# A change to a kernel

A Trainium2 kernel in raw Bass. Each change is traced through the code before it is run; then its result is given, and at the end why.

## The inputs

From the reference program:

~~~python
kernel_name = 'mk_cond_resid_d1_seqx_r4_b29770'
_drawn_inputs = setup_inputs
def setup_inputs(seed: int=0):
    np.random.seed(seed)
    _w = jnp.asarray
    def _rec_inputs():
        import jax
        import jax.numpy as jnp
        _rk = jax.random.key(seed)
        x = -0.000125 + 0.9999 * jax.random.normal(jax.random.fold_in(_rk, 1), (8, 256, 256), jnp.float32)
        _lenS = 256 - jax.random.randint(jax.random.fold_in(_rk, 7), (8,), 0, max(1, 256 // 4) + 1, jnp.int32)
        _lenS2 = 256 - jax.random.randint(jax.random.fold_in(_rk, 8), (8,), 0, max(1, 256 // 4) + 1, jnp.int32)
        cond_1024 = -0.00493535 + 1.00056 * jax.random.normal(jax.random.fold_in(_rk, 11), (8, 256), jnp.float32)
        return (x, cond_1024)
    x, cond_1024 = _rec_inputs()
    def _L0_cond_setup():
        import jax, jax.numpy as jnp
        import numpy as np
        def _lstm(x, h0, Wx, Wh, b):
            H = h0.shape[1]
            xW = jnp.einsum('ntd,dk->ntk', x, Wx) + b
            c0 = jnp.zeros_like(h0)
            def step(carry, xw_t):
                prev_h, prev_c = carry
                a = xw_t + prev_h @ Wh
                i = jax.nn.sigmoid(a[:, :H])
                f = jax.nn.sigmoid(a[:, H:2 * H])
                o = jax.nn.sigmoid(a[:, 2 * H:3 * H])
                g = jnp.tanh(a[:, 3 * H:])
                next_c = f * prev_c + i * g
                next_h = o * jnp.tanh(next_c)
                return ((next_h, next_c), next_h)
            _, hs = jax.lax.scan(step, (h0, c0), jnp.swapaxes(xW, 0, 1))
            return jnp.swapaxes(hs, 0, 1)
        key = jax.random.key(seed)
        k_x, k_h0, k_wx, k_wh = jax.random.split(key, 4)
        N, T, D, H = (64, 128, 256, 256)
        x = jax.random.normal(k_x, (N, T, D), dtype=jnp.float32)
        h0 = jax.random.normal(k_h0, (N, H), dtype=jnp.float32)
        Wx = jax.random.normal(k_wx, (D, 4 * H), dtype=jnp.float32) / jnp.sqrt(jnp.float32(D))
        Wh = jax.random.normal(k_wh, (H, 4 * H), dtype=jnp.float32) / jnp.sqrt(jnp.float32(H))
        b = jnp.zeros((4 * H,), dtype=jnp.float32)
        return {'x': x, 'h0': h0, 'Wx': Wx, 'Wh': Wh, 'b': b}
    _L0_cond_all = _L0_cond_setup()
    _L0_cond_in = {k: v for k, v in _L0_cond_all.items() if k in ('Wx', 'Wh', 'b')}
    del _L0_cond_all
    return {'x': x, 'cond_1024': cond_1024, 'L0_cond_Wx': _L0_cond_in['Wx'], 'L0_cond_Wh': _L0_cond_in['Wh'], 'L0_cond_b': _L0_cond_in['b']}
def setup_inputs(seed=0):
    import zlib
    import numpy as np
    out = dict(_drawn_inputs(seed))
    spreads = {'L0_cond_b': (0.0, 0.1)}
    factors = {'cond_1024': 4.727}
    for name, (base, spread) in spreads.items():
        noise = np.random.default_rng([zlib.crc32(name.encode()), seed]).standard_normal(out[name].shape)
        drawn = base * np.exp(spread * noise) if base else spread * noise
        out[name] = jnp.asarray(drawn.astype(out[name].dtype))
    for name, factor in factors.items():
        out[name] = (out[name] * factor).astype(out[name].dtype)
    return out
~~~

## The kernel

This version passes the check below.

~~~python
from contextlib import ExitStack
import concourse.bass as bass
from concourse import mybir
F32 = mybir.dt.float32
ALU = mybir.AluOpType
ACT = mybir.ActivationFunctionType
def lstm_residual_kernel(nc, x, cond, Wx, Wh, b, out):
    N, T, D = x.shape
    HID = cond.shape[1]
    P = 128
    U = 32
    NA = P // U
    NC = HID // P
    NM = 4 * NC
    I, F, O, G = range(4)
    BLOCK = P // N
    NBLK = T // BLOCK
    BODY = 2
    KEPT = 4
    W = KEPT * N
    LEAD = 4
    FIRST = BLOCK + LEAD
    EACH = U // BLOCK
    NQ = N // EACH
    REST = (T - LEAD) % BLOCK
    BANKS = 6
    STEP = 2 * BANKS * N
    assert D == HID and NC == 2 and T % BLOCK == 0
    PLACE = {(F, 0): 0, (G, 0): 2, (I, 0): 3, (F, 1): 4, (G, 1): 6, (I, 1): 7, (O, 0): 8, (O, 1): 10}
    GAIN = {I: 1.0, F: 1.0, O: 1.0, G: 2.0}
    H_AT = NC * P
    H0_AT = NC * FIRST * N
    B_AT = H0_AT + NC * N
    x_steps = x.rearrange("n t d -> t n d")
    x_squares = x.rearrange("(q e) t (c a j) -> c a e t q j", e=EACH, c=NC, j=U)
    out_squares = out.rearrange("(q e) t (c a j) -> c a e t q j", e=EACH, c=NC, j=U)
    with ExitStack() as ctx:
        def sb(name, shape, dt=F32):
            return ctx.enter_context(nc.sbuf_tensor(name, shape, dt))
        def pb(name):
            return ctx.enter_context(nc.psum_tensor(name, [P, 512], F32))
        def sem(name):
            return ctx.enter_context(nc.semaphore(name))
        wx = sb("wx", [P, NC, 4 * HID])
        wh = sb("wh", [P, NC, 4 * HID])
        wx_piece = [sb(f"wx_piece{s}", [P, P]) for s in range(BODY)]
        b_in = sb("b_in", [NM, P])
        bias = sb("bias", [P, NM])
        ident = sb("ident", [P, P])
        cond_in = sb("cond_in", [N, HID])
        x_first = sb("x_first", [P, D])
        x_lead = sb("x_lead", [LEAD * N, D])
        x_rows = sb("x_rows", [P, D])
        xT_first = sb("xT_first", [P, NC, FIRST * N])
        rows = sb("rows", [P, NBLK + 1, NQ, NC, U])
        xT = sb("xT", [P, NQ, NC, U])
        xT_next = sb("xT_next", [P, NQ, NC, U])
        hist = sb("hist", [P, NQ, NC, EACH, BLOCK])
        hist_last = sb("hist_last", [P, NC, N, REST])
        y_last = sb("y_last", [N * REST, D])
        h_rows = sb("h_rows", [P, NQ, NC, U])
        signal = sb("signal", [1, T])
        xproj_first = sb("xproj_first", [P, FIRST, STEP])
        xproj = [sb(f"xproj{i}", [P, BLOCK, STEP]) for i in range(3)]
        h = sb("h", [P, NC, KEPT, N])
        scan_by_first = sb("scan_by_first", [P, 3 * N])
        scan_add = sb("scan_add", [P, NC, 3 * N])
        states_first = sb("states_first", [P, 3 * N])
        tanh_first = sb("tanh_first", [P, N])
        f_second = sb("f_second", [P, N])
        o_second = sb("o_second", [P, N])
        gates_ps = ctx.enter_context(nc.psum_tensor("gates_ps", [P, BANKS, 512], F32))
        proj_ps = pb("proj_ps")
        turn_ps = pb("turn_ps")
        def place(t):
            return KEPT // BODY * (t % BODY)
        def preact(t, bank, count):
            at = N * place(t - 1)
            return gates_ps[:, bank, 0:2 * W].rearrange("p (g w) -> p g w", w=W)[:, 0:count, at:at + N]
        PASS = 512 - 4 * N
        by_second = gates_ps[:, 1, PASS:PASS + 3 * N]
        states_second = turn_ps[:, PASS:PASS + 3 * N]
        tanh_c = (tanh_first[:, :], turn_ps[:, PASS - N:PASS])
        f_gate = (turn_ps[:, PASS - 2 * N:PASS - N], f_second[:, :])
        o_gate = (gates_ps[:, 4, PASS:PASS + N], o_second[:, :])
        scan_by = (scan_by_first[:, :], by_second)
        states = (states_first[:, :], states_second)
        def of_three(tile):
            return tile.rearrange("p (n e) -> p e n", e=3)
        def c_of(c):
            return of_three(states[c])[:, 2, :]
        def projected(t):
            if t < FIRST:
                return xproj_first[:, t, :]
            return xproj[(t - LEAD) // BLOCK % 3][:, (t - LEAD) % BLOCK, :]
        first_ps = [proj_ps, *(gates_ps[:, i, :] for i in range(BANKS)), turn_ps]
        FIRST_ORDER = (NM - 1, *range(NM - 1))
        BY_DVE, BY_ACT = FIRST_ORDER[0:5], FIRST_ORDER[5:NM]
        PARTS = NC * NA * EACH
        wx_loaded = [sem(f"wx_loaded{c}") for c in range(NC)]
        wh_loaded = sem("wh_loaded")
        b_loaded = sem("b_loaded")
        cond_loaded = sem("cond_loaded")
        x_first_loaded = sem("x_first_loaded")
        x_rows_loaded = sem("x_rows_loaded")
        rows_loaded = [sem(f"rows_loaded{i}") for i in range(4)]
        last_loaded = sem("last_loaded")
        rows_stored = sem("rows_stored")
        last_turned = sem("last_turned")
        last_ready = sem("last_ready")
        edges_set = sem("edges_set")
        ident_set = sem("ident_set")
        zeros_set = sem("zeros_set")
        ZEROS = 2 + 2 * NC + 3 + 2
        bias_set = sem("bias_set")
        pads_set = sem("pads_set")
        wh_scaled = sem("wh_scaled")
        x_turned = sem("x_turned")
        xT_first_set = sem("xT_first_set")
        xT_set = sem("xT_set")
        xT_moved = sem("xT_moved")
        piece_go = sem("piece_go")
        piece_done = sem("piece_done")
        xproj_ready = sem("xproj_ready")
        seeded = sem("seeded")
        f_done = [sem(f"f_done{c}") for c in range(NC)]
        ig_done = [sem(f"ig_done{c}") for c in range(NC)]
        o_done = [sem(f"o_done{c}") for c in range(NC)]
        f_ready = [sem(f"f_ready{c}") for c in range(NC)]
        scan_ready = [sem(f"scan_ready{c}") for c in range(NC)]
        c_ready = [sem(f"c_ready{c}") for c in range(NC)]
        factors_ready = [sem(f"factors_ready{c}") for c in range(NC)]
        h_ready = [sem(f"h_ready{c}") for c in range(NC)]
        hist_ready = sem("hist_ready")
        h_turned = sem("h_turned")
        rows_ready = sem("rows_ready")
        block = ctx.enter_context(nc.Block())
        @block.sync
        def _(sp):
            def part(blk, i):
                c, i = divmod(i, NA * EACH)
                a, e = divmod(i, EACH)
                t0 = LEAD + BLOCK * (blk - 1)
                lo, hi = max(t0, 0), min(t0 + BLOCK, T)
                p0 = U * a + BLOCK * e
                return (c, a, e, slice(lo, hi)), rows[p0 + lo - t0:p0 + hi - t0, blk, :, c, :]
            def load_rows(blk, i):
                where, tile = part(blk, i)
                sp.dma_start(tile, x_squares[where]).then_inc(rows_loaded[blk % 4], 16)
            def store_rows(blk, i):
                where, tile = part(blk, i)
                sp.dma_start(out_squares[where], tile).then_inc(rows_stored, 16)
            sp.dma_start(x_first[:, :], x_steps[0:BLOCK]).then_inc(x_first_loaded, 16)
            sp.dma_start(b_in[:, :], b.rearrange("(m p) -> m p", p=P)).then_inc(b_loaded, 16)
            sp.dma_start(cond_in[:, :], cond[:, :]).then_inc(cond_loaded, 16)
            sp.wait_ge(wx_loaded[0], 16)
            sp.dma_start(wh[:, 0, :], Wh[0:P, :]).then_inc(wh_loaded, 16)
            sp.dma_start(x_rows[:, :], x[:, FIRST:FIRST + BLOCK, :]).then_inc(x_rows_loaded, 16)
            sp.wait_ge(edges_set, 2)
            for i in range(PARTS):
                load_rows(0, i)
            for k in range(NBLK):
                for s in range(BLOCK):
                    sp.wait_ge(piece_done, NM + BLOCK * k + s + 1)
                    if s < BLOCK // 2 and k + 3 <= NBLK:
                        for i in range(2):
                            load_rows(k + 3, 2 * s + i)
                    if s >= BLOCK // 2 and k < 2:
                        for i in range(2):
                            load_rows(k + 1, 2 * s - BLOCK + i)
                    if s >= BLOCK // 2:
                        sp.wait_ge(rows_ready, k + 1)
                        for i in range(2):
                            store_rows(k, 2 * s - BLOCK + i)
                    if s == 0 and k == NBLK - 1:
                        sp.dma_start(y_last[:, :], x[:, T - REST:T, :]).then_inc(last_loaded, 16)
            sp.wait_ge(last_ready, 1)
            sp.dma_start(out[0:N // 2, T - REST:T, :], y_last[0:N // 2 * REST, :]).then_inc(rows_stored, 16)
            sp.wait_ge(rows_stored, 16 * (PARTS * NBLK + 2))
        @block.gpsimd
        def _(pool):
            nc.gpsimd.memset(ident[:, :], 0.0).then_inc(ident_set, 1)
            pool.wait_ge(ident_set, 1)
            nc.gpsimd.affine_select(out=ident[:, :], in_=ident[:, :], compare_op=ALU.not_equal, fill=1.0,
                                    base=0, pattern=[[-1, P]], channel_multiplier=1).then_inc(ident_set, 1)
            for blk in (0, NBLK):
                nc.gpsimd.memset(rows[:, blk, :, :, :], 0.0).then_inc(edges_set, 1)
            for tile in (xproj_first, *xproj):
                nc.gpsimd.memset(tile[:, :, :], 0.0).then_inc(pads_set, 1)
            def keep_h(group):
                for c in range(NC):
                    pool.wait_ge(h_ready[c], BODY * (group + 1) + 1)
                blk, at = divmod(BODY * group - LEAD, BLOCK)
                if at == 0 and blk < NBLK - 1:
                    pool.wait_ge(h_turned, blk + 1)
                for c in range(NC):
                    new = h[:, c, 0:KEPT:KEPT // BODY, :]
                    if blk < NBLK - 1:
                        last = nc.gpsimd.tensor_copy(hist[:, :, c, :, at:at + BODY], new.rearrange("p t (q e) -> p q e t", q=NQ))
                    else:
                        last = nc.gpsimd.tensor_copy(hist_last[:, c, :, at:at + BODY], new.rearrange("p t n -> p n t"))
                last.then_inc(hist_ready, 1)
            for c in range(NC):
                pool.wait_ge(wx_loaded[c], 16)
            for t in range(T):
                pool.wait_ge(h_ready[1], t + 1)
                if t and t % BODY == 0:
                    keep_h(t // BODY - 1)
                if t % BLOCK == 0 and 0 < t < T - BLOCK:
                    pool.wait_ge(piece_done, NM + t)
                    pool.wait_ge(xT_set, t // BLOCK + 1)
                    nc.gpsimd.tensor_copy(xT[:, :, :, :], xT_next[:, :, :, :]).then_inc(xT_moved, 1)
                m, c = divmod(t % (NM * NC), NC)
                copied = nc.gpsimd.tensor_copy(wx_piece[t % BODY][:, :], wx[:, c, P * m:P * (m + 1)])
                if t % NC == 0:
                    pool.wait_ge(xproj_ready, BLOCK + t)
                    if t == 0:
                        pool.wait_ge(xT_set, 1)
                    nc.gpsimd.memset(signal[:, t:t + 1], 0.0).then_inc(piece_go, 1)
                else:
                    copied.then_inc(piece_go, 1)
            keep_h(T // BODY - 1)
        @block.scalar
        def _(act):
            act.dma_start(x_lead[:, :], x_steps[BLOCK:FIRST]).then_inc(x_first_loaded, 16)
            for c in range(NC):
                act.dma_start(wx[:, c, :], Wx[P * c:P * (c + 1), :]).then_inc(wx_loaded[c], 16)
            act.dma_start(wh[:, 1, :], Wh[P:2 * P, :]).then_inc(wh_loaded, 16)
            def seed(t, banks):
                if t == 0:
                    act.wait_ge(xproj_ready, BLOCK)
                elif t >= FIRST and (t - LEAD) % BLOCK == 0:
                    act.wait_ge(xproj_ready, BLOCK * ((t - LEAD) // BLOCK + 1))
                at = N * place(t - 1)
                places = projected(t).rearrange("p (r g n) -> p r g n", g=2, n=N)
                return nc.scalar.copy(gates_ps[:, banks, 0:2 * W].rearrange("p r (g w) -> p r g w", w=W)[:, :, :, at:at + N],
                                      places[:, banks, :, :])
            early, late = slice(0, 3), slice(3, BANKS)
            def forget(t, c):
                act.wait_ge(f_done[c], t + 1)
                nc.scalar.activation(f_gate[c], preact(t, 2 * c, 1)[:, 0, :], ACT.Sigmoid).then_inc(f_ready[c], 1)
            def enter(t, c):
                act.wait_ge(ig_done[c], t + 1)
                nc.scalar.activation(of_three(scan_by[c])[:, 1:3, :], preact(t, 2 * c + 1, 2), ACT.Sigmoid).then_inc(scan_ready[c], 1)
            def output(t, c):
                act.wait_ge(o_done[c], t + 1)
                return nc.scalar.activation(o_gate[c], preact(t, 4 + c, 1)[:, 0, :], ACT.Sigmoid)
            def cell(t, c):
                act.wait_ge(c_ready[c], t + 1)
                return nc.scalar.activation(tanh_c[c], c_of(c), ACT.Tanh, scale=2.0)
            act.wait_ge(zeros_set, 1)
            nc.scalar.activation(f_second[:, :], states_first[:, 0:N], ACT.Sigmoid)
            act.wait_ge(bias_set, 2)
            act.wait_ge(pads_set, 3)
            for m in BY_ACT:
                q, c = divmod(m, NC)
                at = N * PLACE[q, c]
                act.wait_ge(piece_done, FIRST_ORDER.index(m) + 1)
                nc.scalar.activation(xproj_first[:, :, at:at + N],
                                     first_ps[m][:, 0:FIRST * N].rearrange("p (t n) -> p t n", n=N), ACT.Identity,
                                     bias=bias[:, m:m + 1], scale=GAIN[q]).then_inc(xproj_ready, NC)
            act.wait_ge(zeros_set, ZEROS)
            seed(0, early)
            seed(0, late).then_inc(seeded, 1)
            for t in range(T):
                forget(t, 0)
                enter(t, 0)
                forget(t, 1)
                if t + 1 < T:
                    seed(t + 1, early)
                enter(t, 1)
                cell(t, 0)
                output(t, 0).then_inc(factors_ready[0], 1)
                output(t, 1)
                cell(t, 1).then_inc(factors_ready[1], 1)
                if t + 1 < T:
                    act.wait_ge(h_ready[0], t + 2)
                    seed(t + 1, late).then_inc(seeded, 1)
            act.wait_ge(last_ready, 1)
            act.dma_start(out[N // 2:N, T - REST:T, :], y_last[N // 2 * REST:N * REST, :]).then_inc(rows_stored, 16)
        @block.vector
        def _(dve):
            def copy_proj(count, m, tile, ps):
                q, c = divmod(m, NC)
                at = N * PLACE[q, c]
                to = tile[:, :, at:at + N]
                if tile is xproj_first:
                    ps = ps.rearrange("p (t n) -> p t n", n=N)
                else:
                    to, ps = to.rearrange("p t n -> p n t"), ps.rearrange("p (n t) -> p n t", n=N)
                dve.wait_ge(piece_done, count)
                return nc.vector.tensor_scalar(to, ps, GAIN[q], bias[:, m:m + 1], ALU.mult, ALU.add)
            def squares(tile):
                return tile.rearrange("p q c i -> p (q c i)")
            def turn_x(blk):
                dve.wait_ge(rows_loaded[blk % 4], 16 * PARTS * (blk // 4 + 1))
                if blk > 3:
                    dve.wait_ge(xT_moved, blk - 3)
                nc.vector.transpose(squares(xT_next[:, :, :, :]), squares(rows[:, blk, :, :, :])).then_inc(xT_set, 1)
            def turn_h(blk):
                dve.wait_ge(hist_ready, (BLOCK * blk + LEAD) // BODY)
                nc.vector.transpose(squares(h_rows[:, :, :, :]), hist[:, :, :, :, :].rearrange("p q c e t -> p (q c e t)")
                                    ).then_inc(h_turned, 1)
            def add_h(blk):
                dve.wait_ge(rows_loaded[blk % 4], 16 * PARTS * (blk // 4 + 1))
                dve.wait_ge(h_turned, blk + 1)
                nc.vector.tensor_tensor(squares(rows[:, blk, :, :, :]), squares(h_rows[:, :, :, :]),
                                        squares(rows[:, blk, :, :, :]), ALU.add).then_inc(rows_ready, 1)
            def step(t):
                def keep(c):
                    dve.wait_ge(f_ready[c], t + 1)
                    nc.vector.tensor_tensor(of_three(scan_add[:, c, :])[:, 2, :], f_gate[c], c_of(c), ALU.mult).then_inc(scan_ready[c], 1)
                def new_c(c):
                    dve.wait_ge(scan_ready[c], 2 * (t + 1))
                    nc.vector.tensor_tensor_scan(states[c], scan_by[c], scan_add[:, c, :], 0.0, ALU.mult, ALU.add
                                                 ).then_inc(c_ready[c], 1)
                def hidden(c):
                    dve.wait_ge(factors_ready[c], t + 1)
                    if t % BODY == 0 and t > 0:
                        dve.wait_ge(hist_ready, t // BODY)
                    nc.vector.tensor_tensor(h[:, c, place(t), :], o_gate[c], tanh_c[c], ALU.mult
                                            ).then_inc(h_ready[c], 1)
                keep(0)
                new_c(0)
                keep(1)
                new_c(1)
                hidden(0)
                hidden(1)
            nc.vector.memset(states_first[:, :], 0.0).then_inc(zeros_set, 1)
            nc.vector.memset(scan_by_first[:, :], 0.0).then_inc(zeros_set, 1)
            for c in range(NC):
                for e, value in enumerate((1.0, -0.5)):
                    nc.vector.memset(of_three(scan_add[:, c, :])[:, e, :], value).then_inc(zeros_set, 1)
            nc.vector.memset(hist[:, :, :, :, :], 0.0).then_inc(zeros_set, 1)
            for lo, hi in ((0, place(-1)), (place(-1) + 1, KEPT)):
                nc.vector.memset(h[:, :, lo:hi, :], 0.0).then_inc(zeros_set, 1)
            dve.wait_ge(x_turned, 1)
            nc.vector.tensor_copy(xT_first[:, :, :].rearrange("p c r -> p (c r)"), turn_ps[:, 0:H0_AT]
                                  ).then_inc(xT_first_set, 1)
            nc.vector.tensor_scalar(bias[:, 0:NC * G], turn_ps[:, B_AT:B_AT + NC * G], GAIN[I], None, ALU.mult
                                    ).then_inc(bias_set, 1)
            nc.vector.tensor_scalar(bias[:, NC * G:NM], turn_ps[:, B_AT + NC * G:B_AT + NM], GAIN[G], None, ALU.mult
                                    ).then_inc(bias_set, 1)
            for c in range(NC):
                nc.vector.tensor_scalar(h[:, c, place(-1), :], turn_ps[:, H0_AT + N * c:H0_AT + N * (c + 1)], 1.0, None,
                                        ALU.mult).then_inc(h_ready[c], 1)
            dve.wait_ge(x_turned, 2)
            nc.vector.tensor_copy(xT[:, :, :, :].rearrange("p q c i -> p c q i"),
                                  turn_ps[:, H_AT:H_AT + NC * P].rearrange("p (c q i) -> p c q i", c=NC, q=NQ)
                                  ).then_inc(xT_set, 1)
            dve.wait_ge(bias_set, 2)
            dve.wait_ge(zeros_set, ZEROS - 2)
            dve.wait_ge(pads_set, 3)
            for m in BY_DVE:
                copy_proj(FIRST_ORDER.index(m) + 1, m, xproj_first, first_ps[m][:, 0:FIRST * N]).then_inc(xproj_ready, NC)
            dve.wait_ge(xT_set, 1)
            dve.wait_ge(xproj_ready, BLOCK)
            for tile in (by_second, states_second):
                nc.vector.memset(tile, 0.0).then_inc(zeros_set, 1)
            dve.wait_ge(zeros_set, ZEROS)
            dve.wait_ge(wh_loaded, 16 * NC)
            nc.vector.tensor_scalar(wh[:, :, G * HID:4 * HID], wh[:, :, G * HID:4 * HID], 2.0, None, ALU.mult
                                    ).then_inc(wh_scaled, 1)
            for k in range(NBLK):
                for s in range(BLOCK):
                    step(BLOCK * k + s)
                    if s % NC == NC - 1:
                        m = s // NC
                        copy_proj(NM + BLOCK * k + s + 1, m, xproj[(k + 1) % 3], proj_ps[:, 0:P]).then_inc(xproj_ready, NC)
                    if s == BLOCK - 4 and k + 3 <= NBLK:
                        turn_x(k + 3)
                    if s == 4:
                        turn_h(k)
                    if s == 6:
                        add_h(k)
            dve.wait_ge(last_loaded, 16)
            dve.wait_ge(last_turned, 1)
            nc.vector.tensor_tensor(y_last[:, :], turn_ps[0:N * REST, 0:D], y_last[:, :], ALU.add).then_inc(last_ready, 1)
        @block.tensor
        def _(pe):
            def turn_x():
                for c in range(NC):
                    last = nc.tensor.transpose(turn_ps[:, H_AT + P * c:H_AT + P * (c + 1)], x_rows[:, P * c:P * (c + 1)], ident[:, :])
                last.then_inc(x_turned, 1)
            def recur(c, q, to, z0=0, z1=KEPT):
                bank, at = PLACE[q, to] // 2, W * (PLACE[q, to] % 2) + N * z0
                for a in range(NA):
                    col = HID * q + P * to + U * a
                    last = nc.tensor.matmul(gates_ps[U * a:U * (a + 1), bank, at:at + N * (z1 - z0)],
                                            wh[:, c, col:col + U], h[:, c, z0:z1, :].rearrange("p t n -> p (t n)"),
                                            start=False, stop=(c == NC - 1), skip_group_check=True)
                return last
            def step(t, s):
                z = place(s - 1)
                one = (z, z + 1)
                pe.wait_ge(h_ready[0], t + (s + 1))
                for q in (F, I, G):
                    recur(0, q, 0)
                recur(0, F, 1)
                pe.wait_ge(h_ready[1], t + (s + 1))
                recur(1, F, 0, *one).then_inc(f_done[0], 1)
                recur(1, I, 0, *one)
                recur(1, G, 0, *one).then_inc(ig_done[0], 1)
                recur(1, F, 1).then_inc(f_done[1], 1)
                pe.wait_ge(seeded, t + (s + 1))
                for q in (I, G):
                    recur(0, q, 1)
                recur(1, I, 1, *one)
                recur(1, G, 1, *one).then_inc(ig_done[1], 1)
                for c in range(NC):
                    last = recur(c, O, 0)
                last.then_inc(o_done[0], 1)
                recur(0, O, 1, *((1, KEPT) if s == 0 else (0, place(s))))
                recur(1, O, 1).then_inc(o_done[1], 1)
                c = s % NC
                pe.wait_ge(piece_go, t + (s + 1))
                last = nc.tensor.matmul(proj_ps[:, 0:P], wx_piece[s][:, :], xT[:, :, c, :], start=(c == 0), stop=(c == NC - 1),
                                        skip_group_check=True)
                last.then_inc(piece_done, 1)
            def warm_up(count):
                for _ in range(count):
                    nc.tensor.matmul(gates_ps[:, BANKS - 1, 0:P], ident[:, :], ident[:, :], start=True, stop=True)
            pe.wait_ge(ident_set, 2)
            warm_up(6)
            pe.wait_ge(x_first_loaded, 32)
            for c in range(NC):
                at = FIRST * N * c
                nc.tensor.transpose(turn_ps[:, at:at + P], x_first[:, P * c:P * (c + 1)], ident[:, :])
                nc.tensor.transpose(turn_ps[:, at + P:at + FIRST * N], x_lead[:, P * c:P * (c + 1)],
                                    ident[0:LEAD * N, 0:LEAD * N])
            pe.wait_ge(cond_loaded, 16)
            for c in range(NC):
                nc.tensor.transpose(turn_ps[:, H0_AT + N * c:H0_AT + N * (c + 1)], cond_in[:, P * c:P * (c + 1)],
                                    ident[0:N, 0:N])
            pe.wait_ge(b_loaded, 16)
            nc.tensor.transpose(turn_ps[:, B_AT:B_AT + NM], b_in[:, :], ident[0:NM, 0:NM]).then_inc(x_turned, 1)
            warm_up(2)
            pe.wait_ge(xT_first_set, 1)
            pe.wait_ge(bias_set, 2)
            for c in range(NC):
                pe.wait_ge(h_ready[c], 1)
            for c in range(NC):
                pe.wait_ge(wx_loaded[c], 16)
                for m in FIRST_ORDER:
                    last = nc.tensor.matmul(first_ps[m][:, 0:FIRST * N], wx[:, c, P * m:P * (m + 1)], xT_first[:, c, :],
                                            start=(c == 0), stop=(c == NC - 1), skip_group_check=True)
                    if c == NC - 1:
                        last.then_inc(piece_done, 1)
                    if c == NC - 1 and m == NM - 1:
                        pe.wait_ge(x_rows_loaded, 16)
                        turn_x()
            pe.wait_ge(xproj_ready, BLOCK)
            pe.wait_ge(wh_scaled, 1)
            pe.wait_ge(seeded, 1)
            with pe.Fori(0, T, BODY) as t:
                for s in range(BODY):
                    step(t, s)
            pe.wait_ge(hist_ready, T // BODY)
            for c in range(NC):
                last = nc.tensor.transpose(turn_ps[0:N * REST, P * c:P * (c + 1)],
                                           hist_last[:, c, :, :].rearrange("p n t -> p (n t)"), ident[:, :])
            last.then_inc(last_turned, 1)
_INS = ['x', 'cond_1024', 'L0_cond_Wx', 'L0_cond_Wh', 'L0_cond_b']
_OUTS = [((8, 256, 256), 'float32')]
def kernel(**inputs):
    import numpy as _np
    import concourse.bacc as _bacc
    from concourse import mybir as _mybir
    from concourse.bass_utils import run_bass_kernel_spmd as _run
    nc = _bacc.Bacc("TRN2", target_bir_lowering=False, num_devices=1)
    arrays, args = {}, []
    for name in _INS:
        a = _np.ascontiguousarray(inputs[name])
        arrays[f"in_{name}_dram"] = a
        args.append(nc.dram_tensor(f"in_{name}_dram", a.shape, _mybir.dt.from_np(a.dtype), kind="ExternalInput").ap())
    for i, (shape, dtype) in enumerate(_OUTS):
        dt = _mybir.dt.from_np(_np.dtype(dtype))
        args.append(nc.dram_tensor(f"out_{i}_dram", shape, dt, kind="ExternalOutput").ap())
    lstm_residual_kernel(nc, *args)
    r = _run(nc, [arrays], core_ids=[0])
    got = tuple(r.results[0][f"out_{i}_dram"] for i in range(len(_OUTS)))
    return got[0]
~~~

## The check

Each version is built for the chip and then run in the instruction-level simulator with its race detector on. The run must end, and the outputs must be finite and agree with the reference within bounds. A version can fail by a data race, a semaphore race, a deadlock, NaN or inf, wrong values, a read of memory that it has not written, or a refusal by the build. The simulator fills memory that was never written with NaN and refuses most reads of bytes that still belong to an earlier tile.

## Change 1, to the kernel above

~~~diff
--- before.py
+++ after.py
@@ -29,8 +29,6 @@
     PLACE = {(F, 0): 0, (G, 0): 2, (I, 0): 3, (F, 1): 4, (G, 1): 6, (I, 1): 7, (O, 0): 8, (O, 1): 10}
     GAIN = {I: 1.0, F: 1.0, O: 1.0, G: 2.0}
     H_AT = NC * P
-    H0_AT = NC * FIRST * N
-    B_AT = H0_AT + NC * N
     x_steps = x.rearrange("n t d -> t n d")
     x_squares = x.rearrange("(q e) t (c a j) -> c a e t q j", e=EACH, c=NC, j=U)
     out_squares = out.rearrange("(q e) t (c a j) -> c a e t q j", e=EACH, c=NC, j=U)
@@ -43,13 +41,12 @@
             return ctx.enter_context(nc.semaphore(name))
         wx = sb("wx", [P, NC, 4 * HID])
         wh = sb("wh", [P, NC, 4 * HID])
-        wx_piece = [sb(f"wx_piece{s}", [P, P]) for s in range(BODY)]
-        b_in = sb("b_in", [NM, P])
+        wx_pair = sb("wx_pair", [P, NC, P])
         bias = sb("bias", [P, NM])
         ident = sb("ident", [P, P])
-        cond_in = sb("cond_in", [N, HID])
         x_first = sb("x_first", [P, D])
-        x_lead = sb("x_lead", [LEAD * N, D])
+        x_lead = sb("x_lead", [P, D])
+        edge = sb("edge", [P, D])
         x_rows = sb("x_rows", [P, D])
         xT_first = sb("xT_first", [P, NC, FIRST * N])
         rows = sb("rows", [P, NBLK + 1, NQ, NC, U])
@@ -94,13 +91,17 @@
                 return xproj_first[:, t, :]
             return xproj[(t - LEAD) // BLOCK % 3][:, (t - LEAD) % BLOCK, :]
         first_ps = [proj_ps, *(gates_ps[:, i, :] for i in range(BANKS)), turn_ps]
-        FIRST_ORDER = (NM - 1, *range(NM - 1))
-        BY_DVE, BY_ACT = FIRST_ORDER[0:5], FIRST_ORDER[5:NM]
+        AT_EDGE = 5
+        edge_ps = first_ps[AT_EDGE]
+        BY_DVE, BY_ACT = range(0, NM, 2), range(1, NM, 2)
+        AT_SECOND = 2
         PARTS = NC * NA * EACH
-        wx_loaded = [sem(f"wx_loaded{c}") for c in range(NC)]
+        WX_PARTS = (slice(0, 2 * HID), slice(2 * HID, 4 * HID))
+        wx_loaded0 = [sem(f"wx_loaded0_{i}") for i in range(2)]
+        wx_loaded1 = sem("wx_loaded1")
         wh_loaded = sem("wh_loaded")
-        b_loaded = sem("b_loaded")
-        cond_loaded = sem("cond_loaded")
+        edge_loaded = sem("edge_loaded")
+        padded = sem("padded")
         x_first_loaded = sem("x_first_loaded")
         x_rows_loaded = sem("x_rows_loaded")
         rows_loaded = [sem(f"rows_loaded{i}") for i in range(4)]
@@ -151,10 +152,10 @@
                 where, tile = part(blk, i)
                 sp.dma_start(out_squares[where], tile).then_inc(rows_stored, 16)
             sp.dma_start(x_first[:, :], x_steps[0:BLOCK]).then_inc(x_first_loaded, 16)
-            sp.dma_start(b_in[:, :], b.rearrange("(m p) -> m p", p=P)).then_inc(b_loaded, 16)
-            sp.dma_start(cond_in[:, :], cond[:, :]).then_inc(cond_loaded, 16)
-            sp.wait_ge(wx_loaded[0], 16)
-            sp.dma_start(wh[:, 0, :], Wh[0:P, :]).then_inc(wh_loaded, 16)
+            sp.wait_ge(padded, 3)
+            sp.dma_start(edge[0:N, :], cond[:, :]).then_inc(edge_loaded, 16)
+            sp.dma_start(edge[N:N + NM, 0:P], b.rearrange("(m p) -> m p", p=P)).then_inc(edge_loaded, 16)
+            sp.wait_ge(wx_loaded1, 16)
             sp.dma_start(x_rows[:, :], x[:, FIRST:FIRST + BLOCK, :]).then_inc(x_rows_loaded, 16)
             sp.wait_ge(edges_set, 2)
             for i in range(PARTS):
@@ -187,45 +188,52 @@
                 nc.gpsimd.memset(rows[:, blk, :, :, :], 0.0).then_inc(edges_set, 1)
             for tile in (xproj_first, *xproj):
                 nc.gpsimd.memset(tile[:, :, :], 0.0).then_inc(pads_set, 1)
-            def keep_h(group):
-                for c in range(NC):
-                    pool.wait_ge(h_ready[c], BODY * (group + 1) + 1)
-                blk, at = divmod(BODY * group - LEAD, BLOCK)
+            def keep_h(t):
+                blk, at = divmod(t - LEAD, BLOCK)
                 if at == 0 and blk < NBLK - 1:
                     pool.wait_ge(h_turned, blk + 1)
-                for c in range(NC):
-                    new = h[:, c, 0:KEPT:KEPT // BODY, :]
-                    if blk < NBLK - 1:
-                        last = nc.gpsimd.tensor_copy(hist[:, :, c, :, at:at + BODY], new.rearrange("p t (q e) -> p q e t", q=NQ))
-                    else:
-                        last = nc.gpsimd.tensor_copy(hist_last[:, c, :, at:at + BODY], new.rearrange("p t n -> p n t"))
-                last.then_inc(hist_ready, 1)
-            for c in range(NC):
-                pool.wait_ge(wx_loaded[c], 16)
+                new = h[:, :, place(t), :]
+                if blk < NBLK - 1:
+                    done = nc.gpsimd.tensor_copy(hist[:, :, :, :, at].rearrange("p q c e -> p c q e"),
+                                                 new.rearrange("p c (q e) -> p c q e", q=NQ))
+                else:
+                    done = nc.gpsimd.tensor_copy(hist_last[:, :, :, at], new)
+                done.then_inc(hist_ready, 1)
+            def move_xT(c, count):
+                pool.wait_ge(xT_set, count)
+                nc.gpsimd.tensor_copy(xT[:, :, c, :], xT_next[:, :, c, :]).then_inc(xT_moved, 1)
+            pool.wait_ge(wh_loaded, 16 * NC)
+            nc.gpsimd.tensor_scalar(wh[:, :, G * HID:4 * HID], wh[:, :, G * HID:4 * HID], 2.0, None, ALU.mult
+                                    ).then_inc(wh_scaled, 1)
+            for loaded in (*wx_loaded0, wx_loaded1):
+                pool.wait_ge(loaded, 16)
             for t in range(T):
                 pool.wait_ge(h_ready[1], t + 1)
-                if t and t % BODY == 0:
-                    keep_h(t // BODY - 1)
-                if t % BLOCK == 0 and 0 < t < T - BLOCK:
+                if t:
+                    keep_h(t - 1)
+                blk, at = divmod(t, BLOCK)
+                if at % NC == 0:
                     pool.wait_ge(piece_done, NM + t)
-                    pool.wait_ge(xT_set, t // BLOCK + 1)
-                    nc.gpsimd.tensor_copy(xT[:, :, :, :], xT_next[:, :, :, :]).then_inc(xT_moved, 1)
-                m, c = divmod(t % (NM * NC), NC)
-                copied = nc.gpsimd.tensor_copy(wx_piece[t % BODY][:, :], wx[:, c, P * m:P * (m + 1)])
-                if t % NC == 0:
+                    nc.gpsimd.tensor_copy(wx_pair[:, :, :], wx[:, :, P * (at // NC):P * (at // NC + 1)])
                     pool.wait_ge(xproj_ready, BLOCK + t)
                     if t == 0:
                         pool.wait_ge(xT_set, 1)
-                    nc.gpsimd.memset(signal[:, t:t + 1], 0.0).then_inc(piece_go, 1)
-                else:
-                    copied.then_inc(piece_go, 1)
-            keep_h(T // BODY - 1)
+                elif at == BLOCK - 1 and blk + 2 < NBLK:
+                    pool.wait_ge(piece_done, NM + t)
+                    move_xT(0, blk + 2)
+                elif at == 1 and 0 < blk and blk + 1 < NBLK:
+                    move_xT(1, blk + 1)
+                nc.gpsimd.memset(signal[:, t:t + 1], 0.0).then_inc(piece_go, 1)
+            pool.wait_ge(h_ready[1], T + 1)
+            keep_h(T - 1)
         @block.scalar
         def _(act):
-            act.dma_start(x_lead[:, :], x_steps[BLOCK:FIRST]).then_inc(x_first_loaded, 16)
-            for c in range(NC):
-                act.dma_start(wx[:, c, :], Wx[P * c:P * (c + 1), :]).then_inc(wx_loaded[c], 16)
-            act.dma_start(wh[:, 1, :], Wh[P:2 * P, :]).then_inc(wh_loaded, 16)
+            act.dma_start(x_lead[0:LEAD * N, :], x_steps[BLOCK:FIRST]).then_inc(x_first_loaded, 16)
+            for i, cols in enumerate(WX_PARTS):
+                act.dma_start(wx[:, 0, cols], Wx[0:P, cols]).then_inc(wx_loaded0[i], 16)
+            act.dma_start(wx[:, 1, :], Wx[P:2 * P, :]).then_inc(wx_loaded1, 16)
+            for c in range(NC):
+                act.dma_start(wh[:, c, :], Wh[P * c:P * (c + 1), :]).then_inc(wh_loaded, 16)
             def seed(t, banks):
                 if t == 0:
                     act.wait_ge(xproj_ready, BLOCK)
@@ -255,11 +263,11 @@
             for m in BY_ACT:
                 q, c = divmod(m, NC)
                 at = N * PLACE[q, c]
-                act.wait_ge(piece_done, FIRST_ORDER.index(m) + 1)
+                act.wait_ge(piece_done, m + 1)
                 nc.scalar.activation(xproj_first[:, :, at:at + N],
                                      first_ps[m][:, 0:FIRST * N].rearrange("p (t n) -> p t n", n=N), ACT.Identity,
                                      bias=bias[:, m:m + 1], scale=GAIN[q]).then_inc(xproj_ready, NC)
-            act.wait_ge(zeros_set, ZEROS)
+            act.wait_ge(zeros_set, ZEROS - 1)
             seed(0, early)
             seed(0, late).then_inc(seeded, 1)
             for t in range(T):
@@ -295,10 +303,10 @@
             def turn_x(blk):
                 dve.wait_ge(rows_loaded[blk % 4], 16 * PARTS * (blk // 4 + 1))
                 if blk > 3:
-                    dve.wait_ge(xT_moved, blk - 3)
+                    dve.wait_ge(xT_moved, NC * (blk - 3))
                 nc.vector.transpose(squares(xT_next[:, :, :, :]), squares(rows[:, blk, :, :, :])).then_inc(xT_set, 1)
             def turn_h(blk):
-                dve.wait_ge(hist_ready, (BLOCK * blk + LEAD) // BODY)
+                dve.wait_ge(hist_ready, BLOCK * blk + LEAD)
                 nc.vector.transpose(squares(h_rows[:, :, :, :]), hist[:, :, :, :, :].rearrange("p q c e t -> p (q c e t)")
                                     ).then_inc(h_turned, 1)
             def add_h(blk):
@@ -316,8 +324,8 @@
                                                  ).then_inc(c_ready[c], 1)
                 def hidden(c):
                     dve.wait_ge(factors_ready[c], t + 1)
-                    if t % BODY == 0 and t > 0:
-                        dve.wait_ge(hist_ready, t // BODY)
+                    if t >= BODY:
+                        dve.wait_ge(hist_ready, t + 1 - BODY)
                     nc.vector.tensor_tensor(h[:, c, place(t), :], o_gate[c], tanh_c[c], ALU.mult
                                             ).then_inc(h_ready[c], 1)
                 keep(0)
@@ -326,6 +334,9 @@
                 new_c(1)
                 hidden(0)
                 hidden(1)
+            for tile, p in ((x_lead, LEAD * N), (x_lead, P // 2)):
+                nc.vector.memset(tile[p:2 * p, :], 0.0).then_inc(padded, 1)
+            nc.vector.memset(edge[:, :], 0.0).then_inc(padded, 1)
             nc.vector.memset(states_first[:, :], 0.0).then_inc(zeros_set, 1)
             nc.vector.memset(scan_by_first[:, :], 0.0).then_inc(zeros_set, 1)
             for c in range(NC):
@@ -335,32 +346,30 @@
             for lo, hi in ((0, place(-1)), (place(-1) + 1, KEPT)):
                 nc.vector.memset(h[:, :, lo:hi, :], 0.0).then_inc(zeros_set, 1)
             dve.wait_ge(x_turned, 1)
-            nc.vector.tensor_copy(xT_first[:, :, :].rearrange("p c r -> p (c r)"), turn_ps[:, 0:H0_AT]
-                                  ).then_inc(xT_first_set, 1)
-            nc.vector.tensor_scalar(bias[:, 0:NC * G], turn_ps[:, B_AT:B_AT + NC * G], GAIN[I], None, ALU.mult
+            for c in range(NC):
+                nc.vector.tensor_copy(xT_first[:, c, :], turn_ps[:, 2 * P * c:2 * P * c + FIRST * N]).then_inc(xT_first_set, 1)
+            dve.wait_ge(x_turned, 2)
+            nc.vector.tensor_scalar(bias[:, 0:NC * G], edge_ps[:, N:N + NC * G], GAIN[I], None, ALU.mult).then_inc(bias_set, 1)
+            nc.vector.tensor_scalar(bias[:, NC * G:NM], edge_ps[:, N + NC * G:N + NM], GAIN[G], None, ALU.mult
                                     ).then_inc(bias_set, 1)
-            nc.vector.tensor_scalar(bias[:, NC * G:NM], turn_ps[:, B_AT + NC * G:B_AT + NM], GAIN[G], None, ALU.mult
-                                    ).then_inc(bias_set, 1)
-            for c in range(NC):
-                nc.vector.tensor_scalar(h[:, c, place(-1), :], turn_ps[:, H0_AT + N * c:H0_AT + N * (c + 1)], 1.0, None,
-                                        ALU.mult).then_inc(h_ready[c], 1)
-            dve.wait_ge(x_turned, 2)
-            nc.vector.tensor_copy(xT[:, :, :, :].rearrange("p q c i -> p c q i"),
-                                  turn_ps[:, H_AT:H_AT + NC * P].rearrange("p (c q i) -> p c q i", c=NC, q=NQ)
-                                  ).then_inc(xT_set, 1)
+            for c in range(NC):
+                nc.vector.tensor_scalar(h[:, c, place(-1), :], edge_ps[:, P * c:P * c + N], 1.0, None, ALU.mult
+                                        ).then_inc(h_ready[c], 1)
             dve.wait_ge(bias_set, 2)
             dve.wait_ge(zeros_set, ZEROS - 2)
             dve.wait_ge(pads_set, 3)
             for m in BY_DVE:
-                copy_proj(FIRST_ORDER.index(m) + 1, m, xproj_first, first_ps[m][:, 0:FIRST * N]).then_inc(xproj_ready, NC)
+                copy_proj(m + 1, m, xproj_first, first_ps[m][:, 0:FIRST * N]).then_inc(xproj_ready, NC)
+                if m == AT_SECOND:
+                    dve.wait_ge(xproj_ready, NC)
+                    nc.vector.memset(by_second, 0.0).then_inc(zeros_set, 1)
+            dve.wait_ge(x_turned, 3)
+            nc.vector.tensor_copy(xT[:, :, :, :].rearrange("p q c i -> p c q i"),
+                                  turn_ps[:, H_AT:H_AT + NC * P].rearrange("p (c q i) -> p c q i", c=NC, q=NQ)
+                                  ).then_inc(xT_set, 1)
             dve.wait_ge(xT_set, 1)
-            dve.wait_ge(xproj_ready, BLOCK)
-            for tile in (by_second, states_second):
-                nc.vector.memset(tile, 0.0).then_inc(zeros_set, 1)
+            nc.vector.memset(states_second, 0.0).then_inc(zeros_set, 1)
             dve.wait_ge(zeros_set, ZEROS)
-            dve.wait_ge(wh_loaded, 16 * NC)
-            nc.vector.tensor_scalar(wh[:, :, G * HID:4 * HID], wh[:, :, G * HID:4 * HID], 2.0, None, ALU.mult
-                                    ).then_inc(wh_scaled, 1)
             for k in range(NBLK):
                 for s in range(BLOCK):
                     step(BLOCK * k + s)
@@ -414,48 +423,52 @@
                 recur(1, O, 1).then_inc(o_done[1], 1)
                 c = s % NC
                 pe.wait_ge(piece_go, t + (s + 1))
-                last = nc.tensor.matmul(proj_ps[:, 0:P], wx_piece[s][:, :], xT[:, :, c, :], start=(c == 0), stop=(c == NC - 1),
+                last = nc.tensor.matmul(proj_ps[:, 0:P], wx_pair[:, s, :], xT[:, :, c, :], start=(c == 0), stop=(c == NC - 1),
                                         skip_group_check=True)
                 last.then_inc(piece_done, 1)
             def warm_up(count):
                 for _ in range(count):
                     nc.tensor.matmul(gates_ps[:, BANKS - 1, 0:P], ident[:, :], ident[:, :], start=True, stop=True)
             pe.wait_ge(ident_set, 2)
-            warm_up(6)
+            warm_up(4)
             pe.wait_ge(x_first_loaded, 32)
-            for c in range(NC):
-                at = FIRST * N * c
-                nc.tensor.transpose(turn_ps[:, at:at + P], x_first[:, P * c:P * (c + 1)], ident[:, :])
-                nc.tensor.transpose(turn_ps[:, at + P:at + FIRST * N], x_lead[:, P * c:P * (c + 1)],
-                                    ident[0:LEAD * N, 0:LEAD * N])
-            pe.wait_ge(cond_loaded, 16)
-            for c in range(NC):
-                nc.tensor.transpose(turn_ps[:, H0_AT + N * c:H0_AT + N * (c + 1)], cond_in[:, P * c:P * (c + 1)],
-                                    ident[0:N, 0:N])
-            pe.wait_ge(b_loaded, 16)
-            nc.tensor.transpose(turn_ps[:, B_AT:B_AT + NM], b_in[:, :], ident[0:NM, 0:NM]).then_inc(x_turned, 1)
-            warm_up(2)
-            pe.wait_ge(xT_first_set, 1)
-            pe.wait_ge(bias_set, 2)
-            for c in range(NC):
-                pe.wait_ge(h_ready[c], 1)
-            for c in range(NC):
-                pe.wait_ge(wx_loaded[c], 16)
-                for m in FIRST_ORDER:
+            pe.wait_ge(padded, 3)
+            for i, tile in enumerate((x_first, x_lead)):
+                for c in range(NC):
+                    at = P * (2 * c + i)
+                    last = nc.tensor.transpose(turn_ps[:, at:at + P], tile[:, P * c:P * (c + 1)], ident[:, :])
+            last.then_inc(x_turned, 1)
+            pe.wait_ge(edge_loaded, 32)
+            for c in range(NC):
+                last = nc.tensor.transpose(edge_ps[:, P * c:P * (c + 1)], edge[:, P * c:P * (c + 1)], ident[:, :])
+            last.then_inc(x_turned, 1)
+            warm_up(1)
+            for c in range(NC):
+                pe.wait_ge(xT_first_set, c + 1)
+                for m in range(NM):
+                    if c == 0 and m % (NM // 2) == 0:
+                        pe.wait_ge(wx_loaded0[m // (NM // 2)], 16)
+                    if c == 1 and m == 0:
+                        pe.wait_ge(wx_loaded1, 16)
+                    if c == 0 and m == AT_EDGE:
+                        pe.wait_ge(bias_set, 2)
+                        for half in range(NC):
+                            pe.wait_ge(h_ready[half], 1)
+                    if c == 0 and m == NM - 1:
+                        pe.wait_ge(xT_first_set, NC)
                     last = nc.tensor.matmul(first_ps[m][:, 0:FIRST * N], wx[:, c, P * m:P * (m + 1)], xT_first[:, c, :],
                                             start=(c == 0), stop=(c == NC - 1), skip_group_check=True)
                     if c == NC - 1:
                         last.then_inc(piece_done, 1)
-                    if c == NC - 1 and m == NM - 1:
-                        pe.wait_ge(x_rows_loaded, 16)
-                        turn_x()
             pe.wait_ge(xproj_ready, BLOCK)
+            pe.wait_ge(x_rows_loaded, 16)
+            turn_x()
             pe.wait_ge(wh_scaled, 1)
             pe.wait_ge(seeded, 1)
             with pe.Fori(0, T, BODY) as t:
                 for s in range(BODY):
                     step(t, s)
-            pe.wait_ge(hist_ready, T // BODY)
+            pe.wait_ge(hist_ready, T)
             for c in range(NC):
                 last = nc.tensor.transpose(turn_ps[0:N * REST, P * c:P * (c + 1)],
                                            hist_last[:, c, :, :].rearrange("p n t -> p (n t)"), ident[:, :])
~~~

### Trace

1. The diff, in order.
 - `H0_AT` and `B_AT` go. `wx_pair` replaces two `wx_piece` tiles. `edge` replaces `b_in` and `cond_in`. `x_lead` grows to [128,256].
 - `FIRST_ORDER` goes. `edge_ps = first_ps[5]`, which is `gates_ps` bank 4. `BY_DVE` is 0,2,4,6 and `BY_ACT` is 1,3,5,7.
 - New semaphores: `wx_loaded0[2]`, `wx_loaded1`, `edge_loaded`, `padded`.
 - SP: cond and b go into `edge` after `padded` 3; `x_rows` waits for `wx_loaded1`.
 - Pool: `keep_h` runs per step, `move_xT` per half, `wx_pair` is copied every second step, and the doubling of G in `wh` moves here.
 - ACT: the loads are split, and the wait becomes `ZEROS - 1`.
 - DVE: pads, two `xT_first` copies, bias and h0 from `edge_ps`, an early `by_second` memset, and the `xT` copy after `x_turned` 3; the `wh` scaling is gone.
 - PE: full-size transposes, new waits in the first projection, `turn_x` after `xproj_ready` 16, and a final `hist_ready` of T.

2. Padding of `x_lead` and `edge`. The memsets cover `x_lead` rows 32:64 and 64:128, and all of `edge`. The DMA fills `x_lead` rows 0:32. `edge` is loaded after `padded` 3, so cond and b cannot be overwritten by the memset. PE waits for `x_first_loaded` 32, `padded` 3 and `edge_loaded` 32, so every transposed byte has been written.

3. Column layout. For c the x transposes land at 256c and 256c+128, and the copy takes 256c to 256c+160: 128 columns of `x_first`, then 32 of `x_lead`. For `edge`, c=0 gives cond in columns 0:8 and b in 8:16; c=1 gives cond in 128:136. The readers take `P*c:P*c+N`, `N:N+4*...` and up to `N+NM`=16. These agree.

4. Does PE overwrite `edge_ps` or `turn_ps` while DVE reads? Bank 4 is written at m=5 after `bias_set` 2 and both `h_ready`. `turn_ps` is written at m=7 after `xT_first_set` 2. The warm-up uses bank 5. `pe.wait_ge(xT_first_set, NC)` closes it.

5. Zeros. ZEROS = 2+4+3+2 = 11. DVE reaches 9 before the projections, `by_second` makes 10, and `states_second` makes 11. ACT's wait for 10 covers `by_second` before `seed`. The zeroed h slots reach PE through ACT: `seeded` follows that wait.

6. `dve.wait_ge(xproj_ready, NC)` at m=2. Who can meet 2? DVE's m=0 adds 2, ACT's m=1 adds 2, and DVE's m=2 adds 2. ACT and DVE do not order one another here, so the wait for 2 does not name one increment. The memset that follows touches bank 1 columns 480:504; the matmuls of m=2 wrote columns 0:160 and DVE has waited for `piece_done` 3. So no data depends on this wait, but its increment is ambiguous. It stays as a possible semaphore race.

7. The `wh` doubling on Pool. `wh_loaded` 32 is the total of both DMAs, and PE waits for `wh_scaled`. Operands are SBUF, legal for GpSimd. What else did the removed DVE instruction carry? Before, it stood behind the `xT` copy out of `turn_ps` and behind the `states_second` memset, each awaited by DVE, so `wh_scaled` told PE that DVE had left `turn_ps`. From Pool it says nothing of DVE. This needs following.

8. Who touches `turn_ps` at the start of the loop? PE's `turn_x` writes columns 256:512 and adds `x_turned` 3. DVE then reads 256:512 in the `xT` copy, and next writes 480:504 with `nc.vector.memset(states_second, 0.0)`. ACT's first loop instruction is `forget(0, 0)`, which writes `f_gate[0]` = `turn_ps[:, 464:472]`, columns inside the range DVE reads.

 ACT's waits before it: `zeros_set` 10, `xproj_ready` 16, then `f_done[0]` 1. Neither of the first two includes the `xT` copy or the last memset. `f_done[0]` comes from PE's step 0, whose waits are `wh_scaled` 1 (Pool), `seeded` 1 (ACT), and `h_ready` 1 for both halves (set long before).

 Pool's wait for `xT_set` 1 leads to `piece_go`, which PE awaits only at the end of step 0, after `f_done[0]` was raised. So no chain runs from DVE's read to ACT's write.

9. Can the two be told apart by anything else? PE goes from `turn_x` straight into the loop if `wh_scaled` and `seeded` stand, while DVE is just starting its copy. The Trainium skill's page on PSUM says that ScalarE and VectorE accesses to one bank and quadrant must be kept apart, and that reads count too. Here the bytes even overlap: columns 464:472 belong to the second c half of x for the first in-loop projection. The `states_second` memset meets the same write in the same bank. This is an unordered read and write of PSUM.

10. `wx_pair`. At even t Pool waits for `piece_done` NM+t, so steps up to t-1 are done, then copies both halves; step t uses half 0 and t+1 half 1. t=0 waits for 8, and t=254 for 262. Correct.

11. `move_xT`. Half 0 moves at t=15 after `piece_done` 23, so its last reader, step 14, is done. Half 1 moves at t=17, after the wait for NM+16 at t=16 covered step 15. `xT_set` 2 is met by `turn_x(3)` at s=12 of k=0. The last moves serve block 14. `turn_x(4)` awaits `xT_moved` 2, reached at t=17, before t=28. No cycle.

12. `keep_h`. Step t's `hidden` awaits `hist_ready` t-1, so step t-2 has been copied out of the shared slot. `turn_h(0)` wants 4, reached at Pool's t=4. `keep_h(4)` awaits `h_turned` 1, which DVE raises after step 4. `turn_h(15)` wants 244, and `hist_last` takes t=244..255. The end wants 256, met by `keep_h(255)`.

13. Weighing. Layouts, counts and the build show no fault. The main finding is step 8: moving the `wh` doubling to Pool and the `xT` copy behind the `BY_DVE` loop, together with lowering ACT's wait to `ZEROS - 1`, removed the edges that kept ACT's first `f_gate[0]` write behind DVE's `xT` copy, and no other wait replaces them. The mixed wait of step 6 is second, since nothing rests on it. The forecast is a data race on `turn_ps` between VectorE and ScalarE at the first step.

Verdict before the run: it fails with a data race (chance of passing: 22 in 100).

### Result

The version failed with a semaphore race.

~~~text
SemaphoreRace: DVE (I-7180) waits for semaphore $128 xproj_ready >= 2, which can be met by DVE (I-7176) (incremented it to 2) and also by DVE (I-7176) (incremented it to 2), DVE (I-7178) (incremented it to 6): on hardware the wait may pass after either.
~~~

## Trying a fix

Step 6 found it: `dve.wait_ge(xproj_ready, NC)` is the message's wait for 2, and ACT's m=1 adds the 2 missing between I-7176's 2 and I-7178's 6. No data needs the wait, so it goes. Step 8's `turn_ps` race needs ACT held for `ZEROS` before `forget(0, 0)`.

~~~diff
--- before.py
+++ after.py
@@ -271,4 +271,5 @@
             seed(0, early)
             seed(0, late).then_inc(seeded, 1)
+            act.wait_ge(zeros_set, ZEROS)
             for t in range(T):
                 forget(t, 0)
@@ -362,5 +363,4 @@
                 copy_proj(m + 1, m, xproj_first, first_ps[m][:, 0:FIRST * N]).then_inc(xproj_ready, NC)
                 if m == AT_SECOND:
-                    dve.wait_ge(xproj_ready, NC)
                     nc.vector.memset(by_second, 0.0).then_inc(zeros_set, 1)
             dve.wait_ge(x_turned, 3)
~~~

With the ambiguous wait gone, `piece_done` 3 still precedes the memset, whose columns 480:504 are disjoint from the projection's. The new ACT wait for 11 follows DVE's `xT` copy through `xT_set` and leaves the early seed alone. It cannot close a cycle, since `turn_x` needs only `xproj_ready` 16 and `x_rows_loaded`. The remaining risk is another hidden race in the reworked Pool copies or first projection. Chance of passing: 83 in 100.

The patched version passed the check.

The pass confirms that both hunks together clear the check; the patched version was not run on a chip. Deleting the wait cures the reported fault and adds no order. The hunk `act.wait_ge(zeros_set, ZEROS)` was not tested alone, so the run does not prove the `turn_ps` race. It gives up one overlap: ACT's `forget(0, 0)` can no longer start before DVE's `xT` copy and last memset are done. The early seeds stay.

## Why change 1 failed

The rule comes from the way a wait for at least a count works: an increment that it does not count, but that can meet it in place of a counted one, must be ordered after the wait, or after the increments that it counted. ACT's m=1 waits only for `piece_done` 2 and DVE's m=0 only for `piece_done` 1, so either may increment first, and ACT's m=1 is ordered after neither. The message names only DVE's m=0 (I-7176) and m=2 (I-7178); ACT's part is inferred from the step from 2 to 6, of which I-7178 adds only 2.

Before the change `dve.wait_ge(xproj_ready, BLOCK)` stood after the whole loop over `BY_DVE`, before both memsets. Its 16 is the sum of all eight increments, so only the complete set meets it.

On a chip this wait, passed early or late, harms nothing, because no data relied on it. The repair's other line, `act.wait_ge(zeros_set, ZEROS)`, does not touch this wait.

The trace in hindsight. Step 6 found the faulty line, then let it stay as "a possible semaphore race". Step 13 put it second "since nothing rests on it". That assumed the check asks whether data depends on a wait. The printed check lists a semaphore race as a failure of its own, so it should have been ranked first.

Steps 7 to 9 traced another gap: ACT's first write of `turn_ps[:, 464:472]` is ordered neither after DVE's `xT` copy nor after the `states_second` memset. The printed code supports that reading, but the message does not name it and it was not run by itself. The patched version does not have it: `act.wait_ge(zeros_set, ZEROS)` stands before the loop, and the last memset follows `dve.wait_ge(xT_set, 1)`.

The counts in steps 5 and 10 to 12 hold on recount. Step 3 misquotes one reader: `N:N+4*...` is not in the code, which reads `N:N + NC * G`, columns 8:14; its conclusion that the layouts agree still holds.

To carry over. Where several engines increment the semaphore of a wait for at least a count, check that each increment the wait does not count, but that can meet it in place of a counted one, is ordered after the wait or after the increments it counted. Under this check, treat a wait that breaks this as a failure even where no data depends on it.
